# A change to a kernel

A Trainium2 kernel in raw Bass. Each change is traced through the code before it is run; then its result is given, and at the end why.

## The inputs

From the reference program:

~~~python
kernel_name = 'mk_gnn_preln_d2_gnn_r8_07b3c5'
~~~

The reference program's inputs, by name, type and shape:

~~~text
x: float32 [12500, 64]
src: int32 [400000]
dst: int32 [400000]
edge_attr_32: float32 [400000, 32]
edge_weight: float32 [400000]
L1_gnn_Wf: float32 [160, 64]
L1_gnn_bf: float32 [64]
L1_gnn_Ws: float32 [160, 64]
L1_gnn_bs: float32 [64]
L1_gnn_Wm: float32 [64, 64]
L1_gnn_bm: float32 [64]
~~~

## The kernel

This version passes the check below. Parts that the changes do not touch are left out, as marked.

~~~python
from contextlib import ExitStack
import concourse.bass as bass
from concourse import mybir
P = 128
F32 = mybir.dt.float32
BF16 = mybir.dt.bfloat16
I32 = mybir.dt.int32
ALU = mybir.AluOpType
ACT = mybir.ActivationFunctionType
AX = mybir.AxisListType
DVE_ENGINE = mybir.EngineType.DVE
SP_ENGINE = mybir.EngineType.SP
POOL_ENGINE = mybir.EngineType.Pool
ACT_ENGINE = mybir.EngineType.Activation
HOPS = 3
GROUP = 5
GROUPS_IN_BODY = 5
SLOTS = 3
CONV_BODY = 10
BATCH = 7
BY_ACT = 3
EARLY = 2
EPS = 1e-5
def build(nc, x, src_t, dst_t, dst_rows, w_t, attr_t, w_f, w_s, b_f, b_s, w_m, b_m, out):
    NODES, FEAT = x.shape
    TILES = src_t.shape[1]
    EDIM = attr_t.shape[0]
    BODY = GROUP * GROUPS_IN_BODY
    ROUNDS = TILES // BODY
    GROUPS = TILES // GROUP
    NT = -(-NODES // P)
    NT_FULL = NODES // P
    NREST = NODES - NT_FULL * P
    NBATCH = NT // BATCH
    RT = -(-(NODES + P) // (P * BATCH)) * BATCH
    RBATCH = RT // BATCH
    RANKS = RT * P
    F2 = 2 * FEAT
    HALVES = [(0, NT // 2), (NT // 2, NT)]
    chunks = [(a, min(a + 512, TILES)) for a in range(0, TILES, 512)]
    assert dst_t.shape[0] == P and TILES % BODY == 0 and NT % BATCH == 0 and FEAT == 64
    CREDIT = BODY
    CONV_ROUNDS = (GROUPS - 1) // CONV_BODY
    TAIL = range(1, GROUPS - CONV_ROUNDS * CONV_BODY)
    assert CONV_BODY % GROUPS_IN_BODY == 0 and CONV_BODY % 2 == 0
    ctx = ExitStack()
    with ctx:
        def sb(name, shape, dt=F32):
            return ctx.enter_context(nc.sbuf_tensor(name, shape, dt))
        def sem(name):
            return ctx.enter_context(nc.semaphore(name))
        def dram(name, shape, dt=F32):
            return nc.dram_tensor(name, shape, dt, kind="Internal").ap()
        h_table = dram("h_table", (NT * P, FEAT))
        src_table = dram("src_table", (NT * P, F2))
        dst_by_rank = dram("dst_by_rank", (RANKS, 3 * F2), BF16)
        base_dram = dram("base_dram", (TILES, 1))
        rel_rows = dram("rel_rows", (1, TILES * P), BF16)
# ... lines 59 to 66 left out
        first_dst = sb("first_dst", [P, TILES])
        gathered = sb("gathered", [P, BODY, F2])
        idx = sb("idx", [P, BODY], I32)
        msg = sb("msg", [P, SLOTS, GROUP, FEAT + 1])
        pick = sb("pick", [P, GROUPS_IN_BODY, GROUP, P])
        iota = sb("iota", [P, P])
# ... lines 73 to 82 left out
        node_idx = sb("node_idx", [P, 2, BATCH], I32)
        w_src = sb("w_src", [FEAT, F2])
        w_dst = sb("w_dst", [FEAT + 1, F2])
        w_edge = sb("w_edge", [P, F2])
        w_out = sb("w_out", [FEAT + 1, FEAT])
        BP = BATCH * P
        scratch = sb("scratch", [P, 4 * BP])
        flat = gathered[:, :, :].rearrange("p j c -> p (j c)")
        def batch_of(memory, n):
            return memory[:, n * BP:(n + 1) * BP].rearrange("p (m c) -> p m c", m=BATCH)
# ... lines 93 to 102 left out
        Q_WIN = 2 * GROUP * 3 * F2 // 2
        rest = w[:, Q_WIN:Q_WIN + BP].rearrange("p (m c) -> p m c", m=BATCH)
        G1 = GROUP * P
        in_group = scratch[:, 0:4 * G1].rearrange("p (n j c) -> p n j c", n=4, j=GROUP)
        e, lg = in_group[:, 2], in_group[:, 3]
        pick_t = scratch[:, 4 * G1:5 * G1].bitcast(BF16).rearrange("p (s j c) -> p s j c", s=2, j=GROUP)
        rows = first_dst[:, 2 * BATCH * FEAT + 3 * BP // 2:2 * BATCH * FEAT + 3 * BP // 2 + G1].bitcast(BF16).rearrange(
            "p (s e) -> p s e", s=2)
        TROWS = -(-TILES // P)
# ... lines 112 to 117 left out
        psum = ctx.enter_context(nc.psum_tensor("psum", [P, 8 * 512], F32))
# ... lines 119 to 121 left out
        iota_conv = psum[:, 1536:1536 + P]
        ps_z = [psum[:, a:a + G1].rearrange("p (j c) -> p j c", j=GROUP) for a in (2048, 3072)]
        ps_rows = psum[:, 0:TROWS * P].rearrange("p (c e) -> p c e", c=TROWS)
        ps_a = [psum[:, a:a + BP].rearrange("p (m c) -> p m c", m=BATCH) for a in (0, 1024)]
# ... lines 126 to 130 left out
        ROW = 96
# ... lines 132 to 167 left out
        first_stored = sem("first_stored")
        first_loaded = sem("first_loaded")
        regs_ready = sem("regs_ready")
        idx_ready = sem("idx_ready")
        gather_done = [sem(f"gather_done_{j}") for j in range(BODY)]
        slot_free = sem("slot_free")
        pick_ready = sem("pick_ready")
        sums_ready = sem("sums_ready")
        sums_added = sem("sums_added")
        staged_by_pool = sem("staged_by_pool")
        staged_by_act = sem("staged_by_act")
        acc_zero = sem("acc_zero")
        turn_done = sem("turn_done")
        turn_copied = sem("turn_copied")
        spread_ready = sem("spread_ready")
        batch_done = sem("batch_done")
        batch_kept = sem("batch_kept")
        residual_done = sem("residual_done")
        node_stored = sem("node_stored")
        node_loaded = sem("node_loaded")
        nodes_ready = sem("nodes_ready")
        node_idx_ready = sem("node_idx_ready")
        node_rows = [[sem(f"node_rows_{s}_{m}") for m in range(BATCH)] for s in range(2)]
        squares_ready = sem("squares_ready")
        centred = sem("centred")
        x_added = sem("x_added")
        q_turned = sem("q_turned")
        q_copied = sem("q_copied")
        q_done = sem("q_done")
        q_kept = sem("q_kept")
        q_stored = sem("q_stored")
        f_staged = sem("f_staged")
        f_turned = sem("f_turned")
        f_copied = sem("f_copied")
        f_done = sem("f_done")
        p_staged = sem("p_staged")
        p_turned = sem("p_turned")
        p_copied = sem("p_copied")
        p_done = sem("p_done")
        p_kept = sem("p_kept")
        p_stored = sem("p_stored")
        split_steps = sem("split_steps")
        group_loaded = [sem(f"group_loaded_{s}") for s in range(2)]
        rows_turned = sem("rows_turned")
        rows_staged = sem("rows_staged")
        rows_stored = sem("rows_stored")
        rows_loaded = [sem(f"rows_loaded_{s}") for s in range(2)]
        pick_t_ready = sem("pick_t_ready")
        z_done = sem("z_done")
        z_ready = sem("z_ready")
        z_read = sem("z_read")
        gate_arg = sem("gate_arg")
        soft_ready = sem("soft_ready")
        logs_ready = sem("logs_ready")
        act_steps = sem("act_steps")
        gate_ready = sem("gate_ready")
        msg_ready = sem("msg_ready")
        f_kept = sem("f_kept")
        out_stored = [sem(f"out_stored_{s}") for s in range(2)]
        h_table_v = h_table.rearrange("(k p) f -> p k f", p=P)
        src_table_v = src_table.rearrange("(k p) f -> p k f", p=P)
        rank_v = dst_by_rank.rearrange("(p j) (n f) -> p j n f", p=P, n=3)
        block = ctx.enter_context(nc.Block())
        def batches(eng, stages, base=0):
            peeled = len(stages) // 2 * 2
            def step(k, o, looped):
                for d, stage_of in enumerate(stages):
                    if looped or 0 <= k - d < NBATCH:
                        stage_of(base + k - d, k - d, (o - d) % 2)
            for k in range(peeled):
                step(k, k, False)
            with eng.Fori(0, (NBATCH - peeled) // 2) as b:
                for s in range(2):
                    step(b * 2 + (peeled + s), s, True)
            for k in range(NBATCH, NBATCH + len(stages) - 1):
                step(k, k, False)
        def window_ranks(eng, k, some):
            _, ranks = nc.values_load_multi_w_load_instructions(
                first_rank_regs[:, bass.ds(k * 8 + some[0], len(some))], engines=[eng],
                min_val=0, max_val=RANKS - P,
                skip_runtime_bounds_check_because="ranks are at most the number of nodes")
            return zip(some, ranks)
        @block.sync
        def _(sp):
            sp.wait_ge(tail_zeroed, 1)
            for n, (a, z1) in enumerate(HALVES):
                z1 = min(z1, NT_FULL)
                sp.dma_start(xs[:, a:z1, :], x[a * P:z1 * P].rearrange("(k p) f -> p k f", p=P)).then_inc(x_half[n], 16)
            sp.dma_start(xs[0:NREST, NT_FULL, :], x[NT_FULL * P:NODES]).then_inc(x_half[1], 16)
            sp.dma_start(src[:, 0:TILES], src_t).then_inc(src_loaded, 16)
            sp.dma_start(src[:, TILES:TILES + BODY], src_t[:, 0:BODY]).then_inc(src_loaded, 16)
            sp.dma_start(w[:, :], w_t).then_inc(w_loaded, 16)
            for dst_ap, a in ((w_dst[0:FEAT], (0, FEAT)), (w_src[:], (FEAT, F2)), (w_edge[0:EDIM], (F2, F2 + EDIM))):
                sp.dma_start(dst_ap[:, 0:FEAT], w_f[a[0]:a[1]]).then_inc(weights_loaded, 16)
                sp.dma_start(dst_ap[:, FEAT:F2], w_s[a[0]:a[1]]).then_inc(weights_loaded, 16)
            sp.dma_start(w_dst[FEAT:FEAT + 1, 0:FEAT], b_f).then_inc(weights_loaded, 16)
            sp.dma_start(w_dst[FEAT:FEAT + 1, FEAT:F2], b_s).then_inc(weights_loaded, 16)
            sp.dma_start(w_out[0:FEAT, :], w_m).then_inc(weights_loaded, 16)
            sp.dma_start(w_out[FEAT:FEAT + 1, :], b_m).then_inc(weights_loaded, 16)
            for n, (a, z1) in enumerate(HALVES):
                sp.wait_ge(h_ready, n + 1)
# ... lines 269 to 271 left out
            FULL = TILES // P
# ... lines 273 to 296 left out
            def store_parts(b):
                sp.wait_ge(q_kept, b + (CREDIT + 1))
                sp.dma_start(rank_v[:, bass.ds(b * BATCH, BATCH), :, :], parts_out).then_inc(q_stored, 16)
# ... lines 300 to 306 left out
            def load_rows(g, s):
                sp.dma_start(rows[:, s, :], rel_rows[:, bass.ds(g * G1, G1)].to_broadcast([P, G1])).then_inc(rows_loaded[s], 16)
            load_rows(0, 0)
            load_rows(1, 1)
            def load_group(g, s):
                _, ranks = nc.values_load_multi_w_load_instructions(
                    base_regs[:, bass.ds(g * 8, GROUP)], engines=[SP_ENGINE], min_val=0, max_val=RANKS - P,
                    skip_runtime_bounds_check_because="ranks are below the number of nodes")
                sp.wait_ge(z_done, g + (CREDIT - 1))
                sp.dma_start(attr[0:EDIM, s, :], attr_t[:, bass.ds(g * (GROUP * P), GROUP * P)]).then_inc(group_loaded[s], 16)
                for j in range(GROUP):
                    sp.dma_start(q_win[:, s, j, :], dst_by_rank[bass.ds(ranks[j], P), :]).then_inc(group_loaded[s], 16)
                if not isinstance(g, int) or g + 2 < GROUPS:
                    sp.wait_ge(pick_t_ready, g + 1)
                    load_rows(g + 2, s)
# ... lines 322 to 326 left out
            def store_result(b, s):
                sp.wait_ge(f_kept, b + (CREDIT + 1))
                sp.dma_start(out[bass.ds(b * BP, BP), :].rearrange("(k p) f -> p k f", p=P),
                             rows_out[s][:, :, 0:FEAT]).then_inc(out_stored[s], 16)
# ... lines 331 to 342 left out
        def _(pool):
# ... lines 344 to 346 left out
            def gather(out_ap, table, index, done):
                pool.indirect_dma_start(out=out_ap, out_offset=None, in_=table,
                                        in_offset=bass.IndirectOffsetOnAxis(ap=index, axis=0)).then_inc(done, 16)
            def gather_group(phase, i, q, table, width):
                g = (phase * ROUNDS + i) * GROUPS_IN_BODY + q
                pool.wait_ge(idx_ready, g + 1)
                pool.wait_ge(slot_free, g * GROUP + GROUP)
                pool.sem_inc(pool_passed, 1)
                for j in range(GROUP):
                    k = q * GROUP + j
                    gather(gathered[:, k, 0:width], table, idx[:, k:k + 1], gather_done[k])
            def stage_batch(n, k, s):
                windows = window_ranks(POOL_ENGINE, k, range(BY_ACT, BATCH))
                pool.wait_ge(turn_done, n + (CREDIT - 1))
                for m, rank in windows:
                    ins = nc.gpsimd.tensor_copy(stage[s][0:FEAT + 1, m, :], acc[0:FEAT + 1, bass.ds(rank, P)])
                ins.then_inc(staged_by_pool, 1)
            def gather_hop(hop, first_round):
                with pool.Fori(first_round, ROUNDS) as i:
                    for q in range(GROUPS_IN_BODY):
                        gather_group(hop, i, q, h_table, FEAT)
                pool.wait_ge(sums_added, (hop + 1) * TILES + CREDIT)
                pool.wait_ge(first_loaded, 16)
                pool.sem_inc(pool_passed, 1)
                batches(pool, [stage_batch], hop * NBATCH)
            pool.wait_ge(table_ready, 16 * NBATCH)
# ... lines 373 to 380 left out
            with pool.Fori(1, HOPS) as hop:
                pool.wait_ge(table_ready, (hop + 1) * (16 * NBATCH))
                pool.sem_inc(pool_passed, 1)
                gather_hop(hop, 0)
            pool.wait_ge(batch_kept, CREDIT + HOPS * NBATCH)
            a, z1 = HALVES[1]
            nc.gpsimd.tensor_tensor(xs[:, a:z1, :], xs[:, a:z1, :], h[:, a:z1, :], ALU.add).then_inc(x_added, 1)
            nc.gpsimd.memset(acc[0:FEAT, :], 0.0).then_inc(acc_zero, 1)
            pool.wait_ge(table_ready, 16 * NBATCH * (HOPS + 2))
            pool.wait_ge(nodes_ready, 1)
            def gather_ranks(b, s):
                pool.wait_ge(q_turned, b + (CREDIT - 1))
                nc.gpsimd.tensor_copy(node_idx[:, s, :], node_i[:, bass.ds(b * BATCH, BATCH)]).then_inc(node_idx_ready, 1)
                pool.wait_ge(node_idx_ready, b + 1)
                pool.sem_inc(pool_passed, 1)
                for m in range(BATCH):
                    gather(node_rows_at[:, s, m, :], h_table, node_idx[:, s, m:m + 1], node_rows[s][m])
# ... lines 398 to 403 left out
            with pool.Fori(0, ROUNDS) as i:
                for q in range(GROUPS_IN_BODY):
                    gather_group(HOPS, i, q, src_table, F2)
            pool.wait_ge(sums_added, (HOPS + 1) * TILES + CREDIT)
            batches(pool, [stage_batch], HOPS * NBATCH)
            def stage_rows(n, k, s):
                pool.wait_ge(f_turned, n + (CREDIT - 1))
                nc.gpsimd.tensor_copy(stage[s][:, :, 0:FEAT], h[:, bass.ds(n * BATCH, BATCH), :]).then_inc(f_staged, 1)
# ... lines 412 to 414 left out
        def _(act):
            act.sem_inc(slot_free, CREDIT)
            act.sem_inc(p_stored, 16 * CREDIT)
            act.sem_inc(q_stored, 16 * CREDIT)
            act.sem_inc(out_stored[0], 16 * CREDIT)
            act.sem_inc(out_stored[1], 16 * CREDIT)
            act.dma_start(dst_now, dst_t).then_inc(dst_loaded, 16)
            act.dma_start(dst_before[1:P - 15, :], dst_t[0:P - 16, :]).then_inc(dst_loaded, 16)
# ... lines 423 to 425 left out
            def std(n):
                a, z1 = HALVES[(n - 1) % 2]
                act.wait_ge(centred, n)
                nc.scalar.activation(squares[n % 2][:, 0:z1 - a, :], h[:, a:z1, :], ACT.Square).then_inc(squares_ready, 1)
                act.wait_ge(var_ready, n)
                nc.scalar.activation(stats[:, 2, a:z1], stats[:, 1, a:z1], ACT.Sqrt, bias=eps[:, :],
                                     scale=1.0 / FEAT).then_inc(std_ready, 1)
# ... lines 433 to 442 left out
            FULL = TILES // P
            nc.scalar.copy(rows_stage[:, 0:FULL, :], ps_rows[:, 0:FULL, :]).then_inc(rows_staged, 1)
            nc.scalar.copy(rows_stage[0:TILES - FULL * P, FULL, :], ps_rows[0:TILES - FULL * P, FULL, :]).then_inc(rows_staged, 1)
            def scale_group(phase, i, q):
                r = phase * ROUNDS + i
                g = r * GROUPS_IN_BODY + q
                t = i * BODY + q * GROUP
                act.wait_ge(sums_ready, g * GROUP + (CREDIT - GROUP))
                nc.scalar.copy(msg[:, q % SLOTS, :, FEAT], first_dst[:, bass.ds(t, GROUP)])
                for j in range(GROUP):
                    k = q * GROUP + j
                    act.wait_ge(gather_done[k], r * 16 + 16)
                    nc.scalar.activation(msg[:, q % SLOTS, j, 0:FEAT], gathered[:, k, 0:FEAT], ACT.Copy,
                                         scale=w[:, bass.ds(t + j, 1)]).then_inc(slot_free, 1)
                nc.scalar.copy(idx[:, q * GROUP:(q + 1) * GROUP], src[:, bass.ds(t + BODY, GROUP)]).then_inc(idx_ready, 1)
            def stage_batch(n, k, s):
                windows = window_ranks(ACT_ENGINE, k, range(BY_ACT))
                act.wait_ge(turn_done, n + (CREDIT - 1))
                for m, rank in windows:
                    ins = nc.scalar.copy(stage[s][0:FEAT + 1, m, :], acc[0:FEAT + 1, bass.ds(rank, P)])
                ins.then_inc(staged_by_act, 1)
            def copy_turned(n, k, s):
                act.wait_ge(turn_done, n + (CREDIT + 1))
                nc.scalar.copy(turned[s][:, :, 0:FEAT + 1], ps_a[s][:, :, 0:FEAT + 1]).then_inc(turn_copied, 1)
            def keep_batch(n, k, s):
                act.wait_ge(batch_done, n + (CREDIT + 1))
                nc.scalar.copy(h[:, bass.ds(k * BATCH, BATCH), :], ps_b[s][:, :, 0:FEAT]).then_inc(batch_kept, 1)
            act.wait_ge(w_loaded, 16)
            act.wait_ge(flags_ready, 2)
            with act.Fori(0, HOPS) as hop:
                with act.Fori(0, ROUNDS) as i:
                    for q in range(GROUPS_IN_BODY):
                        scale_group(hop, i, q)
                act.wait_ge(sums_added, (hop + 1) * TILES + CREDIT)
                act.wait_ge(first_loaded, 16)
                act.wait_ge(rows_stored, 32)
                act.sem_inc(act_passed, 1)
                batches(act, [stage_batch, copy_turned, keep_batch], hop * NBATCH)
            std(3)
            std(4)
            act.wait_ge(h_ready, 4)
            act.wait_ge(residual_done, 1)
            def copy_node_rows(b):
                act.wait_ge(q_turned, b + (CREDIT + 1))
                nc.scalar.copy(turned[1][0:FEAT, :, :], ps_a[1][0:FEAT, :, :]).then_inc(q_copied, 1)
            with act.Fori(0, NBATCH) as b:
                act.wait_ge(p_turned, b + CREDIT)
                nc.scalar.copy(p_stage[:, :, 0:FEAT], h[:, bass.ds(b * BATCH, BATCH), :]).then_inc(p_staged, 1)
                act.wait_ge(p_turned, b + (CREDIT + 1))
                nc.scalar.copy(turned[0][0:FEAT, :, :], ps_a[0][0:FEAT, :, :]).then_inc(p_copied, 1)
                copy_node_rows(b)
            for b in range(NBATCH, RBATCH):
                copy_node_rows(b)
            def next_indices(g, q):
                nc.scalar.copy(idx[:, q * GROUP:(q + 1) * GROUP],
                               src[:, bass.ds(g * GROUP + BODY, GROUP)]).then_inc(idx_ready, 1)
            def gate_of(g):
                act.wait_ge(gate_arg, g + 1)
                nc.scalar.activation(lg[:, :, 0:FEAT], lg[:, :, 0:FEAT], ACT.Exp).then_inc(gate_ready, 1)
            def log_terms(g, s):
                act.wait_ge(z_ready, g + 1)
                nc.scalar.activation(e, ps_z[s], ACT.Abs).then_inc(act_steps, 1)
                act.wait_ge(act_steps, g * 2 + 1)
                nc.scalar.activation(e, e, ACT.Exp, scale=-1.0).then_inc(act_steps, 1)
                act.wait_ge(act_steps, g * 2 + 2)
                act.wait_ge(msg_ready, g + CREDIT)
                nc.scalar.activation(lg, e, ACT.Ln, bias=1.0).then_inc(logs_ready, 1)
            def conv_step(i, o):
                g = i * CONV_BODY + o
                gate_of(g)
                if not isinstance(i, int) or g + 1 < GROUPS:
                    log_terms(g + 1, (o + 1) % 2)
                    if not isinstance(i, int) or g + 1 + GROUPS_IN_BODY < GROUPS:
                        next_indices(g + 1, (o + 1) % GROUPS_IN_BODY)
            nc.scalar.preload_act_table_set("natural_log_exp_and_others")
            log_terms(0, 0)
            next_indices(0, 0)
            conv_step(0, 0)
            with act.Fori(0, CONV_ROUNDS) as i:
                for o in range(1, CONV_BODY + 1):
                    conv_step(i, o)
            for o in TAIL:
                conv_step(CONV_ROUNDS, o)
            act.wait_ge(sums_added, (HOPS + 1) * TILES + CREDIT)
            batches(act, [stage_batch, copy_turned], HOPS * NBATCH)
            act.wait_ge(residual_done, 2)
            def copy_rows(n, k, s):
                act.wait_ge(f_turned, n + (CREDIT + 1))
                nc.scalar.copy(turned[s][0:FEAT, :, :], ps_a[s][0:FEAT, :, :]).then_inc(f_copied, 1)
            batches(act, [copy_rows])
        @block.tensor
        def _(pe):
            pe.sem_inc(sums_ready, CREDIT)
            pe.sem_inc(p_turned, CREDIT)
            pe.sem_inc(z_done, CREDIT)
            pe.sem_inc(q_turned, CREDIT)
            pe.sem_inc(turn_done, CREDIT)
            pe.sem_inc(batch_done, CREDIT)
            pe.sem_inc(f_turned, CREDIT)
            pe.wait_ge(tri_ready, 1)
            pe.wait_ge(flags_ready, 1)
            for n, (a, z1) in enumerate(chunks):
                pe.matmul(psum[:, n * 512:n * 512 + z1 - a], tri[:, :], is_first[:, a:z1],
                          start=True, stop=True).then_inc(rel_turned, 1)
            for n, (a, z1) in enumerate(chunks):
                pe.wait_ge(rel_copied, n + 1)
                if a == 0:
                    pe.matmul(psum[0:1, 0:1], ident[:, 0:1], is_first[:, 0:1], start=True, stop=True)
                    pe.matmul(psum[0:1, 1:z1], ident[:, 0:1], is_first[:, 1:z1], start=True, stop=False)
                    pe.matmul(psum[0:1, 1:z1], tri[:, P - 1:P], is_first[:, 0:z1 - 1],
                              start=False, stop=True).then_inc(rel_turned, 1)
                else:
                    to = psum[0:1, n * 512:n * 512 + z1 - a]
                    pe.matmul(to, ident[:, 0:1], is_first[:, a:z1], start=True, stop=False)
                    pe.matmul(to, tri[:, P - 1:P], is_first[:, a - 1:z1 - 1],
                              start=False, stop=True).then_inc(rel_turned, 1)
            pe.wait_ge(steps_ready, len(chunks))
            for c in range(TROWS):
                n = min(P, TILES - c * P)
                mm = pe.transpose(ps_rows[0:n, c, :], rel[:, c * P:c * P + n], ident[:, :])
            mm.then_inc(rows_turned, 1)
            pe.wait_ge(rows_staged, 2)
            def sum_group(phase, i, q):
                n0 = ((phase * ROUNDS + i) * GROUPS_IN_BODY + q) * GROUP
                pe.wait_ge(sums_added, n0 + (CREDIT - GROUP))
                for j in range(GROUP):
                    pe.wait_ge(slot_free, n0 + (CREDIT + j + 1))
                    pe.wait_ge(pick_ready, n0 + (j + 1))
                    pe.matmul(ps_sums[q % SLOTS][0:FEAT + 1, j, :], msg[:, q % SLOTS, j, :], pick[:, q, j, :],
                              start=True, stop=True).then_inc(sums_ready, 1)
            def turn_batch(n, k, s):
                pe.wait_ge(staged_by_pool, n + 1)
                pe.wait_ge(staged_by_act, n + 1)
                for m in range(BATCH):
                    mm = pe.transpose(ps_a[s][:, m, 0:FEAT + 1], stage[s][0:FEAT + 1, m, :], ident[0:FEAT + 1, 0:FEAT + 1])
                mm.then_inc(turn_done, 1)
            def spread_batch(n, k, s):
                pe.wait_ge(spread_ready, n + 1)
                pe.wait_ge(batch_kept, n + (CREDIT - 1))
                for m in range(BATCH):
                    mm = pe.matmul(ps_b[s][:, m, 0:FEAT], spread[s][:, m, :], turned[s][:, m, 0:FEAT], start=True, stop=True)
                mm.then_inc(batch_done, 1)
            with pe.Fori(0, HOPS) as hop:
                with pe.Fori(0, ROUNDS) as i:
                    for q in range(GROUPS_IN_BODY):
                        sum_group(hop, i, q)
                batches(pe, [turn_batch, spread_batch], hop * NBATCH)
            def turn_nodes(b):
                pe.wait_ge(p_staged, b + 1)
                pe.sem_inc(pe_passed, 1)
                for m in range(BATCH):
                    mm = pe.transpose(ps_a[0][0:FEAT, m, :], p_stage[:, m, 0:FEAT], ident[:, :])
                mm.then_inc(p_turned, 1)
            def turn_ranks(i, s):
                for m in range(BATCH):
                    pe.wait_ge(node_rows[s][m], i * 16 + 16)
                pe.sem_inc(pe_passed, 1)
                for m in range(BATCH):
                    mm = pe.transpose(ps_a[1][0:FEAT, m, :], node_rows_at[:, s, m, :], ident[:, :])
                mm.then_inc(q_turned, 1)
            def project_nodes(b):
                pe.wait_ge(p_copied, b + 1)
                pe.wait_ge(p_kept, b + CREDIT)
                for m in range(BATCH):
                    mm = pe.matmul(ps_b[0][:, m, :], turned[0][0:FEAT, m, :], w_src[:, :], start=True, stop=True)
                mm.then_inc(p_done, 1)
            def project_ranks(b):
                pe.wait_ge(q_copied, b + 1)
                pe.wait_ge(q_kept, b + CREDIT)
                for m in range(BATCH):
                    mm = pe.matmul(ps_b[1][:, m, :], turned[1][0:FEAT + 1, m, :], w_dst[:, :], start=True, stop=True)
                mm.then_inc(q_done, 1)
            pe.wait_ge(weights_loaded, 16 * 10)
            pe.wait_ge(residual_done, 1)
            with pe.Fori(0, NBATCH // 2) as i:
                for s in range(2):
                    turn_nodes(i * 2 + s)
                    turn_ranks(i, s)
                    project_nodes(i * 2 + s)
                    project_ranks(i * 2 + s)
            for b in range(NBATCH, RBATCH):
                turn_ranks(b // 2, b % 2)
                project_ranks(b)
            pe.wait_ge(p_kept, CREDIT + NBATCH)
            pe.wait_ge(q_kept, CREDIT + RBATCH)
            PHASE0 = HOPS * TILES
            def edge_products(i, o):
                g, s = i * CONV_BODY + o, o % 2
                pe.wait_ge(pick_t_ready, g + 1)
                pe.wait_ge(group_loaded[s], (i * (CONV_BODY // 2) + (o // 2 + 1)) * (16 * (GROUP + 1)))
                pe.wait_ge(z_read, g + (CREDIT - 1))
                for j in range(GROUP):
                    for n in range(3):
                        pe.matmul(ps_z[s][:, j, :], pick_t[:, s, j, :], q_win[:, s, j, n * F2:(n + 1) * F2],
                                  start=(n == 0), stop=False)
                    mm = pe.matmul(ps_z[s][:, j, :], attr[:, s, j * P:(j + 1) * P], w_edge[:, :], start=False, stop=True)
                mm.then_inc(z_done, 1)
            def sum_messages(i, o):
                g, s = i * CONV_BODY + o, o % 2
                pe.wait_ge(msg_ready, g + (CREDIT + 1))
                pe.wait_ge(pick_ready, g * GROUP + (PHASE0 + GROUP))
                pe.wait_ge(sums_added, g * GROUP + (PHASE0 + CREDIT - GROUP))
                for j in range(GROUP):
                    if j == GROUP - 1:
                        pe.wait_ge(sums_added, g * GROUP + (PHASE0 + CREDIT))
                    pe.matmul(conv_sums[s][j][0:FEAT], msg[:, s, j, 0:FEAT], pick[:, o % GROUPS_IN_BODY, j, :],
                              start=True, stop=True).then_inc(sums_ready, 1)
            def conv_step(i, o):
                looped = not isinstance(i, int)
                if looped or i * CONV_BODY + o + 2 < GROUPS:
                    edge_products(i, o + 2)
                sum_messages(i, o)
            for g in range(2):
                edge_products(0, g)
            conv_step(0, 0)
            with pe.Fori(0, CONV_ROUNDS) as i:
                for o in range(1, CONV_BODY + 1):
                    conv_step(i, o)
            for o in TAIL:
                conv_step(CONV_ROUNDS, o)
            batches(pe, [turn_batch, spread_batch], HOPS * NBATCH)
            def turn_rows(n, k, s):
                pe.wait_ge(f_staged, n + 1)
                pe.sem_inc(pe_passed, 1)
                for m in range(BATCH):
                    mm = pe.transpose(ps_a[s][0:FEAT, m, :], stage[s][:, m, 0:FEAT], ident[:, :])
                mm.then_inc(f_turned, 1)
            def last_products(n, k, s):
                pe.wait_ge(f_copied, n + 1)
                pe.wait_ge(f_kept, n + (CREDIT - 1))
                for m in range(BATCH):
                    mm = pe.matmul(ps_b[s][:, m, 0:FEAT], turned[s][0:FEAT + 1, m, :], w_out[:, :], start=True, stop=True)
                mm.then_inc(f_done, 1)
            batches(pe, [turn_rows, last_products])
        @block.vector
        def _(dve):
            v = nc.vector
            count = [0]
            def step(ins):
                count[0] += 1
                ins.then_inc(dve_chain, 1)
                dve.wait_ge(dve_chain, count[0])
            step(v.memset(w_edge[:, :], 0.0))
            v.memset(xs[:, NT_FULL, :], 0.0).then_inc(tail_zeroed, 1)
            dve.sem_inc(sums_added, CREDIT)
            dve.sem_inc(p_kept, CREDIT)
            dve.sem_inc(q_kept, CREDIT)
            dve.sem_inc(batch_kept, CREDIT)
            dve.sem_inc(z_read, CREDIT)
            dve.sem_inc(msg_ready, CREDIT)
            dve.sem_inc(f_kept, CREDIT)
            step(v.memset(dst_before[0:1, 0:1], -1))
            step(v.memset(eps[:, :], EPS))
            step(v.memset(attr[:, :, :], 0.0))
            dve.wait_ge(consts_made, 3)
            step(v.tensor_copy(iota[:, :], iota_i[:, :]))
            step(v.tensor_copy(part[:, 0:1], part_i[:, :]))
            step(v.tensor_copy(nbase[:, :], nbase_i[:, :]))
            step(v.tensor_scalar(part[:, 1:2], part[:, 0:1], 1.0, None, ALU.is_ge))
            step(v.tensor_scalar(part[:, 2:3], part[:, 0:1], float(P), None, ALU.mult))
            step(v.tensor_scalar(part[:, 3:4], part[:, 0:1], -1.0, None, ALU.mult))
            step(v.tensor_scalar(ident[:, :], iota[:, :], part[:, 0:1], None, ALU.is_equal))
            v.tensor_scalar(tri[:, :], iota[:, :], part[:, 0:1], part[:, 1:2], ALU.is_ge, ALU.mult).then_inc(tri_ready, 1)
            def layer_norm(n):
                for half, (a, z1) in enumerate(HALVES):
                    mean, hh = stats[:, 0, a:z1], h[:, a:z1, :]
                    if n == 0:
                        dve.wait_ge(x_half[half], 16 * (half + 1))
                    elif half == 1:
                        dve.wait_ge(x_added, 1)
                    step(v.tensor_reduce(mean, xs[:, a:z1, :], AX.X, ALU.add))
                    step(v.tensor_scalar(mean, mean, 1.0 / FEAT, None, ALU.mult))
                    v.tensor_tensor(hh, xs[:, a:z1, :], mean.unsqueeze(2).to_broadcast([P, z1 - a, FEAT]),
                                    ALU.subtract).then_inc(centred, 1)
                for half, (a, z1) in enumerate(HALVES):
                    hh = h[:, a:z1, :]
                    dve.wait_ge(squares_ready, 2 * n + half + 1)
                    v.tensor_reduce(stats[:, 1, a:z1], squares[(half + 1) % 2][:, 0:z1 - a, :], AX.X, ALU.add).then_inc(var_ready, 1)
                    dve.wait_ge(std_ready, 2 * n + half + 1)
                    step(v.reciprocal(stats[:, 3, a:z1], stats[:, 2, a:z1]))
                    v.scalar_tensor_tensor(out=hh, in0=hh, scalar=0.0,
                                           in1=stats[:, 3, a:z1].unsqueeze(2).to_broadcast([P, z1 - a, FEAT]),
                                           op0=ALU.max, op1=ALU.mult).then_inc(h_ready, 1)
            dve.wait_ge(dst_loaded, 64)
            v.tensor_tensor(is_first, dst_now, dst_before, ALU.not_equal).then_inc(flags_ready, 1)
            dve.wait_ge(flags_ready, 1)
            v.tensor_tensor(first_dst[:, :], is_first, dst_now, ALU.mult).then_inc(flags_ready, 1)
            dve.wait_ge(flags_ready, 2)
            layer_norm(0)
            dve.wait_ge(src_loaded, 32)
            v.tensor_copy(idx[:, :], src[:, 0:BODY]).then_inc(idx_ready, GROUPS_IN_BODY)
            dve.wait_ge(last_loaded, 16)
            dve.wait_ge(rel_turned, 2 * len(chunks))
            step(v.tensor_scalar(is_last_below, last_dst, part[0:NT, 2:3], None, ALU.is_lt))
            step(v.tensor_reduce(small[0:NT, 1:2], is_last_below, AX.X, ALU.add))
            step(v.tensor_scalar(small[0:NT, 1:2], small[0:NT, 1:2], float(TILES - 1), None, ALU.min))
            v.tensor_copy(small_i[0:NT, 0:1], small[0:NT, 1:2]).then_inc(at_ready, 1)
            step(v.memset(ones_row, 1.0))
            dve.wait_ge(steps_ready, len(chunks))
            v.tensor_tensor_scan(base_row, ones_row, steps_row, -1.0, ALU.mult, ALU.add).then_inc(base_ready, 1)
            dve.wait_ge(base_ready, 1)
            v.tensor_copy(base_regs.rearrange("o (g e) -> o g e", e=8)[:, :, 0:GROUP],
                          base_row.rearrange("o (g e) -> o g e", e=GROUP)).then_inc(regs_ready, 1)
            def first_ranks():
                dve.wait_ge(at_gathered, 32)
                step(v.tensor_scalar(below, dst_at, part[0:NT, 2:3], None, ALU.is_lt))
                step(v.tensor_tensor(differs[:, 1:P], dst_at[:, 1:P], dst_at[:, 0:P - 1], ALU.not_equal))
                step(v.memset(differs[:, 0:1], 1.0))
                step(v.tensor_tensor(below, below, differs, ALU.mult))
                step(v.tensor_reduce(small[0:NT, 2:3], below, AX.X, ALU.add))
                step(v.tensor_tensor(small[0:NT, 3:4], small[0:NT, 2:3], small[0:NT, 0:1], ALU.add))
                v.tensor_copy(small_i[0:NT, 1:2], small[0:NT, 3:4]).then_inc(first_ready, 1)
            def make_picks(g, s, numbers):
                v.tensor_tensor(pick[:, s, :, :], numbers.unsqueeze(1).to_broadcast([P, GROUP, P]),
                                rel[:, bass.ds(g * GROUP, GROUP)].unsqueeze(2).to_broadcast([P, GROUP, P]),
                                ALU.is_equal).then_inc(pick_ready, GROUP)
            def load_bases(g):
                _, ranks = nc.values_load_multi_w_load_instructions(
                    base_regs[:, bass.ds(g * 8, GROUP)], engines=[DVE_ENGINE],
                    min_val=0, max_val=RANKS - P,
                    skip_runtime_bounds_check_because="ranks are below the number of nodes")
                return ranks
            def add_sums(n0, ranks, height, ps_sum):
                dve.wait_ge(sums_ready, n0 + (CREDIT + GROUP))
                for j in range(GROUP):
                    dve.wait_ge(sums_added, n0 + (CREDIT + j))
                    to = acc[0:height, bass.ds(ranks[j], P)]
                    v.tensor_tensor(to, to, ps_sum[j][0:height], ALU.add).then_inc(sums_added, 1)
            def make_spread(n, k, s):
                dve.wait_ge(turn_copied, n + 1)
                dve.wait_ge(batch_done, n + (CREDIT - 1))
                for m in range(BATCH):
                    ins = v.tensor_scalar(spread[s][:, m, :], iota[:, :], nbase[:, bass.ds(k * BATCH + m, 1)],
                                          turned[s][:, m, FEAT:FEAT + 1], ALU.add, ALU.is_equal)
                ins.then_inc(spread_ready, 1)
            def hop_step(hop, i, q):
                g = i * GROUPS_IN_BODY + q
                ranks = load_bases(g)
                if not isinstance(i, int) or g + 2 < GROUPS:
                    make_picks(g + 2, (q + 2) % GROUPS_IN_BODY, iota_ps)
                add_sums(hop * TILES + g * GROUP, ranks, FEAT + 1, [ps_sums[q % SLOTS][:, j, :] for j in range(GROUP)])
            dve.wait_ge(rel_copied, len(chunks))
            step(v.tensor_copy(iota_ps, iota[:, :]))
            def begin_hop(hop):
                v.memset(acc[0:FEAT + 1, :], 0.0).then_inc(acc_zero, 1)
                dve.wait_ge(acc_zero, hop + 1)
                dve.wait_ge(batch_kept, hop * NBATCH + CREDIT)
                dve.sem_inc(dve_passed, 1)
                for g in range(2):
                    make_picks(g, g, iota_ps)
            def rest_of_hop(hop, first_round):
                with dve.Fori(first_round, ROUNDS - 1) as i:
                    for q in range(GROUPS_IN_BODY):
                        hop_step(hop, i, q)
                for q in range(GROUPS_IN_BODY):
                    hop_step(hop, ROUNDS - 1, q)
                batches(dve, [make_spread], hop * NBATCH)
                dve.wait_ge(turn_done, (hop + 1) * NBATCH + CREDIT)
# ... lines 801 to 804 left out
            first_ranks()
            rest_of_hop(0, EARLY)
            with dve.Fori(1, HOPS) as hop:
                begin_hop(hop)
                rest_of_hop(hop, 0)
            dve.wait_ge(batch_kept, CREDIT + HOPS * NBATCH)
            a, z1 = HALVES[0]
            step(v.tensor_tensor(xs[:, a:z1, :], xs[:, a:z1, :], h[:, a:z1, :], ALU.add))
            dve.wait_ge(table_ready, 16 * NBATCH * (HOPS + 1))
            layer_norm(1)
            dve.wait_ge(h_ready, 4)
            step(v.memset(turned[0][FEAT:FEAT + 1, :, :], 1.0))
            v.memset(turned[1][FEAT:FEAT + 1, :, :], 1.0).then_inc(residual_done, 1)
            dve.wait_ge(node_loaded, 16)
            v.tensor_copy(node_i[:, :], node_f[:, :]).then_inc(nodes_ready, 1)
            def keep_products(b):
                dve.wait_ge(p_done, b + 1)
                dve.wait_ge(p_stored, b * 16 + 16 * CREDIT)
                v.tensor_copy(rows_out[0], ps_b[0]).then_inc(p_kept, 1)
            def keep_parts(b):
                dve.wait_ge(q_done, b + 1)
                dve.wait_ge(q_stored, b * 16 + 16 * CREDIT)
                k = b * 3
                v.tensor_copy(parts_out[:, :, 0, :], ps_b[1]).then_inc(split_steps, 1)
                dve.wait_ge(split_steps, k + 1)
                v.tensor_tensor(rest, ps_b[1], parts_out[:, :, 0, :], ALU.subtract).then_inc(split_steps, 1)
                dve.wait_ge(split_steps, k + 2)
                v.tensor_copy(parts_out[:, :, 1, :], rest).then_inc(split_steps, 1)
                dve.wait_ge(split_steps, k + 3)
                v.tensor_tensor(parts_out[:, :, 2, :], rest, parts_out[:, :, 1, :], ALU.subtract).then_inc(q_kept, 1)
            with dve.Fori(0, NBATCH // 2) as i:
                for s in range(2):
                    keep_products(i * 2 + s)
                    keep_parts(i * 2 + s)
            for b in range(NBATCH, RBATCH):
                keep_parts(b)
            dve.wait_ge(p_stored, 16 * (CREDIT + NBATCH))
            dve.wait_ge(q_stored, 16 * (CREDIT + RBATCH))
            dve.wait_ge(acc_zero, HOPS + 1)
            def edge_sum(i, o):
                g, q = i * CONV_BODY + o, o % GROUPS_IN_BODY
                dve.wait_ge(z_done, g + (CREDIT + 1))
                for j in range(GROUP):
                    dve.wait_ge(gather_done[q * GROUP + j],
                                i * (16 * CONV_BODY // GROUPS_IN_BODY) + 16 * (o // GROUPS_IN_BODY + HOPS * ROUNDS + 1))
                v.tensor_tensor(ps_z[o % 2], ps_z[o % 2], gathered[:, q * GROUP:(q + 1) * GROUP, :], ALU.add).then_inc(z_ready, 1)
                dve.wait_ge(z_ready, g + 1)
                dve.sem_inc(slot_free, GROUP)
            def log_sums(g, z):
                dve.wait_ge(logs_ready, g + 1)
                v.scalar_tensor_tensor(out=lg[:, :, 0:FEAT], in0=z[:, :, 0:FEAT], scalar=0.0, in1=lg[:, :, 0:FEAT],
                                       op0=ALU.min, op1=ALU.subtract).then_inc(gate_arg, 1)
                v.scalar_tensor_tensor(out=lg[:, :, FEAT:F2], in0=z[:, :, FEAT:F2], scalar=0.0, in1=lg[:, :, FEAT:F2],
                                       op0=ALU.max, op1=ALU.add).then_inc(soft_ready, 1)
            def messages(g, s):
                dve.wait_ge(gate_ready, g + 1)
                dve.wait_ge(soft_ready, g + 1)
                dve.sem_inc(z_read, 1)
                v.tensor_tensor(msg[:, s, :, 0:FEAT], lg[:, :, 0:FEAT], lg[:, :, FEAT:F2], ALU.mult).then_inc(msg_ready, 1)
            def turn_pick(g, s, loads):
                dve.wait_ge(rows_loaded[s], loads * 16)
                dve.wait_ge(z_done, g + (CREDIT - 1))
                v.tensor_scalar(pick_t[:, s, :, :].rearrange("p j c -> p (j c)"), rows[:, s, :], part[:, 0:1], None,
                                ALU.is_equal).then_inc(pick_t_ready, 1)
            def conv_step(i, o):
                looped = not isinstance(i, int)
                g = i * CONV_BODY + o
                if looped or g:
                    ranks = load_bases(g - 1)
                log_sums(g, ps_z[o % 2])
                if looped or g + 1 < GROUPS:
                    edge_sum(i, o + 1)
                messages(g, o % 2)
                if looped or g + 3 < GROUPS:
                    make_picks(g + 3, (o + 3) % GROUPS_IN_BODY, iota_conv)
                    turn_pick(g + 3, (o + 3) % 2, i * (CONV_BODY // 2) + ((o + 3) // 2 + 1))
                if looped or g:
                    add_sums(g * GROUP + (HOPS * TILES - GROUP), ranks, FEAT, conv_sums[(o - 1) % 2])
            step(v.tensor_copy(iota_conv, iota[:, :]))
            for g in range(3):
                make_picks(g, g, iota_conv)
            turn_pick(0, 0, 1)
            turn_pick(1, 1, 1)
            edge_sum(0, 0)
            turn_pick(2, 0, 2)
            conv_step(0, 0)
            with dve.Fori(0, CONV_ROUNDS) as i:
                for o in range(1, CONV_BODY + 1):
                    conv_step(i, o)
            for o in TAIL:
                conv_step(CONV_ROUNDS, o)
            add_sums((GROUPS - 1) * GROUP + HOPS * TILES, load_bases(GROUPS - 1), FEAT, conv_sums[(GROUPS - 1) % 2])
            dve.wait_ge(sums_added, (HOPS + 1) * TILES + CREDIT)
            def add_batch(n, k, s):
                dve.wait_ge(batch_done, n + (CREDIT + 1))
                to = h[:, bass.ds(k * BATCH, BATCH), :]
                v.tensor_tensor(to, to, ps_b[s][:, :, 0:FEAT], ALU.add).then_inc(batch_kept, 1)
            batches(dve, [make_spread, add_batch], HOPS * NBATCH)
            dve.wait_ge(batch_kept, CREDIT + (HOPS + 1) * NBATCH)
            step(v.memset(turned[0][FEAT:FEAT + 1, :, :], 1.0))
            v.memset(turned[1][FEAT:FEAT + 1, :, :], 1.0).then_inc(residual_done, 1)
            def result(n, k, s):
                dve.wait_ge(f_done, n + 1)
                dve.wait_ge(out_stored[s], (n - s) * 8 + 16 * CREDIT)
                v.scalar_tensor_tensor(out=rows_out[s][:, :, 0:FEAT], in0=ps_b[s][:, :, 0:FEAT], scalar=0.0,
                                       in1=xs[:, bass.ds(n * BATCH, BATCH), :],
                                       op0=ALU.max, op1=ALU.add).then_inc(f_kept, 1)
            batches(dve, [result])
def kernel(x, src, dst, edge_attr_32, edge_weight, L1_gnn_Wf, L1_gnn_bf, L1_gnn_Ws, L1_gnn_bs, L1_gnn_Wm, L1_gnn_bm):
    import numpy as np
    import concourse.bacc as bacc
    from concourse.bass_utils import run_bass_kernel_spmd
    def cols(a):
        return np.ascontiguousarray(np.asarray(a).reshape(-1, P).T)
    arrays = {
        "x": np.ascontiguousarray(x),
        "src_t": cols(src),
        "dst_t": cols(dst),
        "dst_rows": np.ascontiguousarray(np.asarray(dst).reshape(-1, P)),
        "w_t": cols(edge_weight),
        "attr_t": np.ascontiguousarray(np.asarray(edge_attr_32).T),
        "w_f": np.ascontiguousarray(L1_gnn_Wf),
        "w_s": np.ascontiguousarray(L1_gnn_Ws),
# ... lines 928 to 933 left out
    args = [nc.dram_tensor(name, a.shape, mybir.dt.from_np(a.dtype), kind="ExternalInput").ap()
            for name, a in arrays.items()]
    out = nc.dram_tensor("out", arrays["x"].shape, F32, kind="ExternalOutput").ap()
# ... lines 937 to 940 left out
~~~

## The check

Each version is built for the chip and then run in the instruction-level simulator with its race detector on. The run must end, and the outputs must be finite and agree with the reference within bounds. A version can fail by a data race, a semaphore race, a deadlock, NaN or inf, wrong values, a read of memory that it has not written, or a refusal by the build. The simulator fills memory that was never written with NaN and refuses most reads of bytes that still belong to an earlier tile. The race detector takes semaphore waits and drains, with what follows from them, as order. Queue order serves between TensorE's matmuls and transposes, except in the row-tile case below; on another engine it does not order a compute instruction's write after an earlier compute instruction's read, whatever the distance. It also counts as data races, when nothing orders them, two engines on one PSUM bank and 32-partition quadrant, reads included; two matmuls from different row tiles of one tiling mode into one bank and quadrant; and two Pool instructions in which different Q7 cores both read or both write the same 16 partitions, the cores being counted from each operand's start partition. A wait on an engine's compute instruction covers its earlier compute instructions. Most reads of SBUF or PSUM bytes last written under another tensor's name are refused, padding included.

## Change 1, to the kernel above

~~~diff
--- before.py
+++ after.py
@@ -215,7 +215,6 @@
         pick_t_ready = sem("pick_t_ready")
         z_done = sem("z_done")
         z_ready = sem("z_ready")
-        z_read = sem("z_read")
         gate_arg = sem("gate_arg")
         soft_ready = sem("soft_ready")
         logs_ready = sem("logs_ready")
@@ -496,9 +495,9 @@
             def next_indices(g, q):
                 nc.scalar.copy(idx[:, q * GROUP:(q + 1) * GROUP],
                                src[:, bass.ds(g * GROUP + BODY, GROUP)]).then_inc(idx_ready, 1)
-            def gate_of(g):
+            def gate_of(g, z):
                 act.wait_ge(gate_arg, g + 1)
-                nc.scalar.activation(lg[:, :, 0:FEAT], lg[:, :, 0:FEAT], ACT.Exp).then_inc(gate_ready, 1)
+                nc.scalar.activation(z[:, :, 0:FEAT], lg[:, :, 0:FEAT], ACT.Exp).then_inc(gate_ready, 1)
             def log_terms(g, s):
                 act.wait_ge(z_ready, g + 1)
                 nc.scalar.activation(e, ps_z[s], ACT.Abs).then_inc(act_steps, 1)
@@ -509,7 +508,7 @@
                 nc.scalar.activation(lg, e, ACT.Ln, bias=1.0).then_inc(logs_ready, 1)
             def conv_step(i, o):
                 g = i * CONV_BODY + o
-                gate_of(g)
+                gate_of(g, ps_z[o % 2])
                 if not isinstance(i, int) or g + 1 < GROUPS:
                     log_terms(g + 1, (o + 1) % 2)
                     if not isinstance(i, int) or g + 1 + GROUPS_IN_BODY < GROUPS:
@@ -630,7 +629,7 @@
                 g, s = i * CONV_BODY + o, o % 2
                 pe.wait_ge(pick_t_ready, g + 1)
                 pe.wait_ge(group_loaded[s], (i * (CONV_BODY // 2) + (o // 2 + 1)) * (16 * (GROUP + 1)))
-                pe.wait_ge(z_read, g + (CREDIT - 1))
+                pe.wait_ge(msg_ready, g + (CREDIT - 1))
                 for j in range(GROUP):
                     for n in range(3):
                         pe.matmul(ps_z[s][:, j, :], pick_t[:, s, j, :], q_win[:, s, j, n * F2:(n + 1) * F2],
@@ -688,7 +687,6 @@
             dve.sem_inc(p_kept, CREDIT)
             dve.sem_inc(q_kept, CREDIT)
             dve.sem_inc(batch_kept, CREDIT)
-            dve.sem_inc(z_read, CREDIT)
             dve.sem_inc(msg_ready, CREDIT)
             dve.sem_inc(f_kept, CREDIT)
             step(v.memset(dst_before[0:1, 0:1], -1))
@@ -856,11 +854,10 @@
                                        op0=ALU.min, op1=ALU.subtract).then_inc(gate_arg, 1)
                 v.scalar_tensor_tensor(out=lg[:, :, FEAT:F2], in0=z[:, :, FEAT:F2], scalar=0.0, in1=lg[:, :, FEAT:F2],
                                        op0=ALU.max, op1=ALU.add).then_inc(soft_ready, 1)
-            def messages(g, s):
+            def messages(g, s, z):
                 dve.wait_ge(gate_ready, g + 1)
                 dve.wait_ge(soft_ready, g + 1)
-                dve.sem_inc(z_read, 1)
-                v.tensor_tensor(msg[:, s, :, 0:FEAT], lg[:, :, 0:FEAT], lg[:, :, FEAT:F2], ALU.mult).then_inc(msg_ready, 1)
+                v.tensor_tensor(msg[:, s, :, 0:FEAT], z[:, :, 0:FEAT], lg[:, :, FEAT:F2], ALU.mult).then_inc(msg_ready, 1)
             def turn_pick(g, s, loads):
                 dve.wait_ge(rows_loaded[s], loads * 16)
                 dve.wait_ge(z_done, g + (CREDIT - 1))
@@ -874,7 +871,7 @@
                 log_sums(g, ps_z[o % 2])
                 if looped or g + 1 < GROUPS:
                     edge_sum(i, o + 1)
-                messages(g, o % 2)
+                messages(g, o % 2, ps_z[o % 2])
                 if looped or g + 3 < GROUPS:
                     make_picks(g + 3, (o + 3) % GROUPS_IN_BODY, iota_conv)
                     turn_pick(g + 3, (o + 3) % 2, i * (CONV_BODY // 2) + ((o + 3) // 2 + 1))
~~~

### Trace

1. The diff, hunk by hunk.
 - The declaration `z_read = sem("z_read")` is removed.
 - ACT `gate_of(g, z)`: the Exp still reads `lg[:, :, 0:FEAT]` (SBUF) but now writes `z[:, :, 0:FEAT]` in PSUM. It still waits on `gate_arg` and increments `gate_ready`.
 - ACT `conv_step` passes `ps_z[o % 2]`.
 - PE `edge_products` waits on `msg_ready` >= g + CREDIT - 1 instead of `z_read`.
 - The DVE prologue loses `dve.sem_inc(z_read, CREDIT)`.
 - DVE `messages(g, s, z)` loses `dve.sem_inc(z_read, 1)` and multiplies `z[:, :, 0:FEAT]` (PSUM) by `lg[:, :, FEAT:F2]`.
 - DVE `conv_step` passes `ps_z[o % 2]`.

2. Geometry. `ps_z` starts at fp32 columns 2048 and 3072, each G1 = 640 columns long. A bank is 512 fp32. So `ps_z[0]` covers columns 2048..2687, all of bank 4 and 128 columns of bank 5. `ps_z[1]` covers 3072..3711, bank 6 and part of bank 7. Each j has F2 = 128 columns: gate half 0..63, soft half 64..127. Both halves of every j therefore lie in the same bank: j = 0..3 in bank 4 (or 6), j = 4 in bank 5 (or 7). All 128 partitions are used, hence all four quadrants.

3. Legality of the new operands. The Exp output is fp32 in PSUM, which ScalarE may write. The product in `messages` has one PSUM tensor input and one SBUF input, within the limit of one PSUM input for VectorE. Its output `msg` is in SBUF. No build refusal comes from here.

4. Does the replaced PE wait keep the old bound? `msg_ready` starts at CREDIT = 25 by `dve.sem_inc(msg_ready, CREDIT)`, and each `messages` adds 1 on completion.
 - For g = 0 and 1 the PE needs 24 and 25: met by the credit.
 - For g = 2 it needs 26, that is, `messages(0)` complete.
 - For g = 12 it needs 36, that is, `messages(10)` complete.
 - For the last, g = GROUPS - 1, it needs `messages(GROUPS - 3)`.
 The same parity of `ps_z` was last used by group g - 2, so the bound fits. `messages(g-2)` itself waited on `gate_ready`, so the Exp's PSUM write is complete too. The PE overwrite is ordered after both.

5. Can that wait close a cycle? PE `conv_step(g)` issues `edge_products(g + 2)` before `sum_messages(g)`. The former needs `messages(g)`. `messages(g)` on DVE needs `gate_ready` g+1 and `soft_ready` g+1; it comes after `edge_sum(g + 1)`, which needs `z_done` for g + 1. That product was issued one PE step earlier. The old `z_read` increment stood behind the same two waits, so nothing upstream of the wait is new. `sum_messages(g)` already waits for `messages(g)`. No cycle appears.

6. Are stale users of `z_read` left? Its declaration, credit, increment and PE wait all go in this diff. The shown code has no other use. Lines left out could not be inspected, but the recorded uses balance.

7. The new Exp write into the z banks: which other engine touches them at that time? The DVE order in `conv_step` for g is `log_sums(g, ps_z[o % 2])`, which issues two instructions:
 - S1 reads `z[:, :, 0:FEAT]` and writes `lg[:, :, 0:FEAT]`, `.then_inc(gate_arg, 1)`;
 - S2 reads `z[:, :, FEAT:F2]` and writes `lg[:, :, FEAT:F2]`, `.then_inc(soft_ready, 1)`.
 ACT `gate_of(g, z)` waits only on `act.wait_ge(gate_arg, g + 1)`. That is met when S1 completes.

8. Run for g = 0. S1 completes and `gate_arg` = 1. ACT may then start the Exp, writing columns 0..63 of each j in banks 4 and 5. S2 stands directly behind S1 on DVE and reads columns 64..127 of each j in banks 4 and 5. S2's completion is signalled by `soft_ready`. Who waits on `soft_ready`? Only DVE `messages`: `dve.wait_ge(soft_ready, g + 1)`. ACT does not. Does another ACT wait before the Exp imply S2? For g = 0 the preceding ACT work is `log_terms(0, 0)` and `next_indices(0, 0)`. Their waits, on `z_ready`, `act_steps` and `msg_ready` >= 25, all lie before S2.

9. Is the reverse order provided, S2 before or after the Exp by a DVE wait? S2 has only `logs_ready` g+1 before it, so nothing makes S2 wait for the Exp either. The pair is unordered both ways. The bytes are disjoint (0..63 against 64..127), but the Trainium skill's PSUM page says that two engines on one bank and 32-partition quadrant at once collide even at disjoint columns, and that guarding must go by bank and quadrant. In the former version the Exp went to `lg` in SBUF, so this overlap did not touch PSUM from ACT.

10. A middle trip, g = 13 (i = 1, o = 3, `ps_z[1]`). The Exp waits for `gate_arg` = 14, set by S1 of group 13. The prior ACT step ran `log_terms(13, 1)`, whose strongest DVE condition is `msg_ready` >= 38, i.e. `messages(12)`. S2 of group 13 is later than that, so banks 6 and 7 are met the same way. The last group, GROUPS - 1, has the same two lines; nothing in `TAIL` adds a wait. Every group has the exposure, 640 columns of output against 640 elements of S2 traffic at half each, started almost together.

11. The remaining accesses. `messages(g)` reads `z[:, :, 0:FEAT]` after `gate_ready`, so it reads the finished Exp values under the same tensor name. `edge_sum(g + 1)` works on the other parity, other banks than the Exp for g. Could ACT's Ln for g + 1 overwrite `lg` too early? `log_terms(g + 1)` waits for `msg_ready` >= g + 1 + CREDIT, i.e. `messages(g)` complete, which covers the read of `lg[:, :, FEAT:F2]` and, through `gate_ready`, the Exp's read of the other half. Abs for g + 1 reads the other z parity while DVE `messages(g)` reads z of g: different banks. The bank of `iota_conv` is 3 (column 1536), away from 4..7. `conv_sums` is defined in left-out lines and is not judged.

12. Values: the Exp result stays fp32 and the product is the same, so neither wrong values nor NaN is expected from the arithmetic alone.

13. Weighing. The semaphore counts and the PE reuse bound hold. The one fault is the Exp's PSUM write gated only by `gate_arg`, beside the second `log_sums` read of the same bank and quadrants. It has no ordering edge on any schedule and arises from the first group of the convolution. The forecast is a data race of the PSUM bank kind.

Verdict before the run: it fails with a data race (chance of passing: 4 in 100).

### Result

The version failed with a data race.

~~~text
PsumBankConflict: PSUM bank conflict (core 0): Activation WRITE(psum) and the earlier DVE READ(psum) both use PSUM bank 4, partitions 0-31, and nothing orders them: the earlier instruction is DVE instruction #11690 and engine Activation is only synchronized with DVE instructions through #11689.
Prior Instruction I-6019 : DVE TensorScalarPtr out=[dt.float32@scratch_set+1984:[[3584, 128], [128, 5], [1, 64]]] in=[dt.float32@psum_set+2112:[[4096, 128], [128, 5], [1, 64]], 0, dt.float32@scratch_set+1984:[[3584, 128], [128, 5], [1, 64]]] op0=AluOpType.max reverse0=False op1=AluOpType.add reverse1=False apply_transpose=False is_tensor_scalar_addr=False is_scalar_tensor_tensor=True is_tensor_tensor_scan=False negate_second_output=False  update:S[soft_ready]++1
Current Instruction I-2072 : ACT Activation wait:S[gate_arg]>=1 out=[dt.float32@psum_set+2048:[[4096, 128], [128, 5], [1, 64]]] in=[dt.float32@scratch_set+1920:[[3584, 128], [128, 5], [1, 64]], 0, 1, 0] func=ActivationFunctionType.Exp  update:S[gate_ready]++1
~~~

## Trying a fix

Steps 8 and 9 found it: the current instruction is the Exp of `gate_of`, waiting only for `gate_arg` >= 1 (#11689); the prior one, DVE #11690 updating `soft_ready`, reads bank 4 too. The Exp needs that completion before it writes.

~~~diff
--- before.py
+++ after.py
@@ -498,4 +498,5 @@
             def gate_of(g, z):
                 act.wait_ge(gate_arg, g + 1)
+                act.wait_ge(soft_ready, g + 1)
                 nc.scalar.activation(z[:, :, 0:FEAT], lg[:, :, 0:FEAT], ACT.Exp).then_inc(gate_ready, 1)
             def log_terms(g, s):
~~~

`soft_ready` >= g + 1 orders both reads of `log_sums` before the Exp in every group. The second read needs only `logs_ready`, which earlier ACT work supplies, so no cycle closes. The next `soft_ready` increment needs logs issued after this wait, so its count is safe. PE reuse still waits for `messages`. The remaining risk is a conflict through PSUM views in left-out lines, which is small because Abs already used these banks. Chance of passing: 93 in 100.

The patched version passed the check.

The pass confirms that waiting for `soft_ready` as well removes the conflict, and no second fault showed in the simulator; the patched version was not run on a chip. It cures the fault and keeps the change. It gives up the overlap of the Exp with the soft-half instruction of `log_sums`, and leaves the `gate_arg` wait redundant. Issuing the soft-half instruction first would also bring it under `gate_arg`; no run tested that order alone.

## Why change 1 failed

The deciding rule, one engine at a time in a bank and quadrant, is in the check and in the Trainium skill's PSUM page. Before the change `gate_of` read and wrote only `lg` in SBUF, so its wait for `gate_arg` alone was enough.

On a chip, that page reports a hardware error and wrong reads when a ScalarE write and a VectorE read overlap in time, even at disjoint columns. A chip would be exposed; this kernel was not run on one.

The trace in hindsight. The forecast was right. Steps 7 to 9 decided it, and they hold. The sizes in step 10 are loosely put: the Exp writes 5 x 64 = 320 columns per partition, and the second read takes 320 elements from PSUM, half of the 640. The recounts hold: `msg_ready` starts at 25, so g = 2 needs 26, g = 12 needs 36, and `log_terms(13, 1)` needs 38. The pass of the patched version bears out, for the simulator, steps 4, 5 and 11: the PE wait on `msg_ready` bounds the reuse of z, no cycle forms, and the read in `messages` is ordered. Step 6 and the bank of `conv_sums` in step 11 rested on left-out lines; the trace marked both.

To carry over. When an engine's access moves from SBUF into a PSUM buffer that another engine uses, check that waits order it before or after each of the other engine's accesses in the same bank and quadrant, disjoint columns included. A wait for the instruction that produced its input does not cover a later instruction of that engine.
